# A change to a kernel

A Trainium2 kernel in Tile for eight cores. Each change is traced through the code before it is run; then its result is given, and at the end why.

## The inputs

From the reference program:

~~~python
kernel_name = 'mk_prb_d1_jaxref_r4_178328'
~~~

The reference program's inputs, by name, type and shape, before any split over the cores:

~~~text
L0_attn_x: bfloat16 [8, 512, 256]
L0_attn_w_kv_down: bfloat16 [256, 128]
L0_attn_w_kv_up: bfloat16 [128, 2048]
L0_attn_w_q: bfloat16 [256, 1024]
L0_attn_w_out: bfloat16 [1024, 256]
L0_ffn_gate_w: bfloat16 [8, 256]
L0_ffn_lb_bias: bfloat16 [8]
L0_ffn_expert_gate_w: bfloat16 [8, 128, 256]
L0_ffn_expert_up_w: bfloat16 [8, 128, 256]
L0_ffn_expert_down_w: bfloat16 [8, 256, 128]
L0_ffn_shared_gate_w: bfloat16 [256, 256]
L0_ffn_shared_up_w: bfloat16 [256, 256]
L0_ffn_shared_down_w: bfloat16 [256, 256]
~~~

## The kernel

This version passes the check below. Lines that stand in the diff are not repeated here, as marked.

~~~python
import ml_dtypes
import numpy as np
import concourse.bass as bass
import concourse.tile as tile
from concourse import mybir
F32 = mybir.dt.float32
F16 = mybir.dt.float16
BF = mybir.dt.bfloat16
ALU = mybir.AluOpType
ACTF = mybir.ActivationFunctionType
AX = mybir.AxisListType
P = 128
NEG = -1.0e30
ALL = [list(range(8))]
def _mask_factors():
    left = np.zeros((64, 2, 2, 128), np.float32)
    right = np.zeros((64, 2, 2, 64), np.float32)
    r = np.arange(64)
    c = np.arange(64)
    left[r, 0, 0, r] = 1.0
    right[:, 0, 0, :] = np.where(c[None, :] > r[:, None], NEG, 0.0)
    left[r[:63], 0, 1, 64 + r[:63]] = 1.0
    left[63, 0, 1, 0:64] = 1.0
    right[:, 0, 1, :] = np.where(c[None, :] > r[:, None], NEG, 0.0)
    right[63, 0, 1, :] = NEG
    left[r[1:], 1, 0, r[1:]] = 1.0
    left[0, 1, 0, 64:128] = 1.0
    right[:, 1, 0, :] = np.where(r[:, None] > c[None, :], NEG, 0.0)
    right[0, 1, 0, :] = NEG
    left[r, 1, 1, 64 + r] = 1.0
    right[:, 1, 1, :] = np.where(r[:, None] > c[None, :], NEG, 0.0)
# ... lines 32 to 39 stand in the diff
    with (
        tc.sbuf_pool(name="const", bufs=1) as cp,
        tc.sbuf_pool(name="work", bufs=2) as wp,
        tc.psum_pool(name="pu", bufs=3) as pu,
# ... lines 44 to 112 stand in the diff
            st = wp.tile([P, 6], F32, name="st")
            nc.vector.bn_stats(out=st[:], in_=x_sb[:, t, :])
# ... lines 115 to 140 stand in the diff
                for c in range(2):
# ... lines 142 to 251 stand in the diff
        def diag_mask(ps, w, npu, N):
            for j in range(npu):
                for f in range(2):
                    c0 = (j + 1) * N - P + f * 64
                    for par in range(2):
# ... lines 257 to 316 stand in the diff
                        h = g * 4 + hh
                        for kb in range(n):
                            nc.tensor.matmul(py[:, hh, :], pt[:, par, j, kb * P:(kb + 1) * P], vaug[:, kb, h, :],
                                             start=first, stop=(kb == n - 1), skip_group_check=True)
# ... lines 321 to 338 stand in the diff
            nc.vector.tensor_tensor(res[:], po[:], x_sb[:, qb, :], ALU.add)
            every = wp.tile([P, 8, 256], BF, name="every", bufs=4)
            with tc.collective(replica_groups=ALL, shared_outs=[every[:]], sems=1) as cc:
                (rs,) = cc.sems
# ... lines 343 to 359 stand in the diff
~~~

## The check

Each version is built for the chip and then run in the instruction-level simulator with its race detector on. The run must end, and the outputs must be finite and agree with the reference within bounds. A version can fail by a data race, a semaphore race, a deadlock, NaN or inf, wrong values, a read of memory that it has not written, or a refusal by the build. The simulator fills memory that was never written with NaN and refuses most reads of bytes that still belong to an earlier tile. Tile gives a tile its slot at its first write; tiles of one tag take their slots in the order in which the code first writes them, while other ready work may be reordered; a deadlock over slots is found when the kernel is built.

## Change 1, to the kernel above

~~~diff
--- before.py
+++ after.py
@@ -32,8 +32,20 @@
     both = np.concatenate([left.reshape(64, -1), right.reshape(64, -1)], axis=1)
     return np.concatenate([both, both], axis=0).astype(ml_dtypes.bfloat16)
 def input_shard_spec():
-    return {"L0_attn_x": (("core_a", "core_b", "hbm"), None, None)}
+    eight = ("core_a", "core_b", "hbm")
+    return {
+        "L0_attn_x": (eight, None, None),
+        "L0_ffn_expert_gate_w": (eight, None, None),
+        "L0_ffn_expert_up_w": (eight, None, None),
+        "L0_ffn_expert_down_w": (eight, None, None),
+        "L0_ffn_shared_gate_w": (eight, None),
+        "L0_ffn_shared_up_w": (eight, None),
+        "L0_ffn_shared_down_w": (eight, None),
+    }
 def kernel(tc: tile.TileContext, ins: dict, outs: list) -> None:
+    with tc.manual_schedule(engines={mybir.EngineType.PE}):
+        _body(tc, ins, outs)
+def _body(tc, ins, outs):
     nc = tc.nc
     out = outs[0]
     x_d = ins["L0_attn_x"]
@@ -44,69 +56,79 @@
         tc.psum_pool(name="pm", bufs=2) as pm,
     ):
         x_sb = cp.tile([P, 4, 256], BF, name="x_sb")
-        nc.sync.dma_start(out=x_sb[:], in_=x_d[0].rearrange("(t p) c -> p t c", p=P))
+        xr = x_d[0].rearrange("(t p) c -> p t c", p=P)
+        nc.sync.dma_start(out=x_sb[:, 0:2], in_=xr[:, 0:2])
+        nc.scalar.dma_start(out=x_sb[:, 2:4], in_=xr[:, 2:4])
         wd = cp.tile([P, 2, 128], BF, name="wd")
-        nc.scalar.dma_start(out=wd[:], in_=ins["L0_attn_w_kv_down"].rearrange("(k p) r -> p k r", p=P))
+        nc.sync.dma_start(out=wd[:], in_=ins["L0_attn_w_kv_down"].rearrange("(k p) r -> p k r", p=P))
+        gw = cp.tile([8, 256], BF, name="gw")
+        nc.scalar.dma_start(out=gw[:], in_=ins["L0_ffn_gate_w"][:, :])
+        wgu = cp.tile([P, 2, 256], BF, name="wgu")
+        nc.sync.dma_start(out=wgu[:, 0], in_=ins["L0_ffn_expert_gate_w"][0])
+        nc.scalar.dma_start(out=wgu[:, 1], in_=ins["L0_ffn_expert_up_w"][0])
+        wdn = cp.tile([P, 2, 128], BF, name="wdn")
+        nc.sync.dma_start(out=wdn[:], in_=ins["L0_ffn_expert_down_w"][0].rearrange("(b h) i -> h b i", b=2))
+        wsh = cp.tile([32, 3, 256], BF, name="wsh")
+        for k, nm in enumerate(("gate", "up", "down")):
+            nc.scalar.dma_start(out=wsh[:, k], in_=ins[f"L0_ffn_shared_{nm}_w"][:, :])
+        wq = cp.tile([P, 2, 1024], BF, name="wq")
+        nc.sync.dma_start(out=wq[:], in_=ins["L0_attn_w_q"].rearrange("(k p) r -> p k r", p=P))
         wup = cp.tile([P, 2048], BF, name="wup")
         nc.sync.dma_start(out=wup[:], in_=ins["L0_attn_w_kv_up"][:, :])
-        wq = cp.tile([P, 2, 1024], BF, name="wq")
-        nc.scalar.dma_start(out=wq[:], in_=ins["L0_attn_w_q"].rearrange("(k p) r -> p k r", p=P))
-        gw = cp.tile([8, 256], BF, name="gw")
-        nc.gpsimd.dma_start(out=gw[:], in_=ins["L0_ffn_gate_w"][:, :])
-        lb = cp.tile([1, 8], BF, name="lb")
-        nc.gpsimd.dma_start(out=lb[:], in_=ins["L0_ffn_lb_bias"].rearrange("(o e) -> o e", o=1))
-        eg = cp.tile([P, 8, 256], BF, name="eg")
-        nc.sync.dma_start(out=eg[:], in_=ins["L0_ffn_expert_gate_w"].rearrange("e i h -> i e h"))
-        eu = cp.tile([P, 8, 256], BF, name="eu")
-        nc.sync.dma_start(out=eu[:], in_=ins["L0_ffn_expert_up_w"].rearrange("e i h -> i e h"))
-        ed = cp.tile([P, 8, 2, 128], BF, name="ed")
-        nc.gpsimd.dma_start(out=ed[:], in_=ins["L0_ffn_expert_down_w"].rearrange("e (b h) i -> h e b i", b=2))
-        sg_w = cp.tile([P, 2, 256], BF, name="sg_w")
-        nc.sync.dma_start(out=sg_w[:], in_=ins["L0_ffn_shared_gate_w"].rearrange("(b i) h -> i b h", b=2))
-        su_w = cp.tile([P, 2, 256], BF, name="su_w")
-        nc.sync.dma_start(out=su_w[:], in_=ins["L0_ffn_shared_up_w"].rearrange("(b i) h -> i b h", b=2))
-        sd_w = cp.tile([P, 2, 256], BF, name="sd_w")
-        nc.gpsimd.dma_start(out=sd_w[:], in_=ins["L0_ffn_shared_down_w"].rearrange("(b h) i -> h b i", b=2))
+        lb = cp.tile([P, 8], BF, name="lb")
+        nc.vector.memset(lb[:], 0.0)
+        nc.sync.dma_start(out=lb[0:1, :], in_=ins["L0_ffn_lb_bias"].rearrange("(o e) -> o e", o=1))
+        cst = cp.tile([P, 4 * 192], BF, name="cst")
+        nc.sync.dma_start(out=cst[:], in_=nc.inline_tensor(_mask_factors(), name="mask_factors")[:, :])
         wo = cp.tile([P, 8, 256], BF, name="wo")
-        nc.gpsimd.dma_start(out=wo[:], in_=ins["L0_attn_w_out"].rearrange("(k p) c -> p k c", p=P))
+        nc.sync.dma_start(out=wo[:], in_=ins["L0_attn_w_out"].rearrange("(k p) c -> p k c", p=P))
+        warm = cp.tile([P, 512], BF, name="warm")
+        nc.vector.memset(warm[:], 0.0)
+        idb = cp.tile([P, P], BF, name="idb")
         id16 = cp.tile([P, P], F16, name="id16")
-        idb = cp.tile([P, P], BF, name="idb")
-        for t in (id16, idb):
+        for t in (idb, id16):
             nc.gpsimd.memset(t[:], 0.0)
             nc.gpsimd.affine_select(out=t[:], in_=t[:], compare_op=ALU.not_equal, fill=1.0, base=0,
                                     pattern=[[-1, P]], channel_multiplier=1)
-        cst = cp.tile([P, 4 * 192], BF, name="cst")
-        nc.gpsimd.dma_start(out=cst[:], in_=nc.inline_tensor(_mask_factors(), name="mask_factors")[:, :])
         m_l = cst[:, 0:512].rearrange("p (w f c) -> p w f c", w=2, f=2)
         m_r = cst[:, 512:768].rearrange("p (w f c) -> p w f c", w=2, f=2)
-        selh = cp.tile([P, 8, P], F16, name="selh")
-        nc.gpsimd.memset(selh[:], 0.0)
-        for b in (0, 64):
-            v = selh[b:b + 64]
-            nc.gpsimd.affine_select(out=v, in_=v, compare_op=ALU.not_equal, fill=1.0, base=0,
-                                    pattern=[[-1, 8], [0, P]], channel_multiplier=1)
-        sele = cp.tile([P, 8, P], BF, name="sele")
-        nc.vector.memset(sele[:], 0.0)
-        v = sele[0:64]
-        nc.gpsimd.affine_select(out=v, in_=v, compare_op=ALU.not_equal, fill=1.0, base=0,
-                                pattern=[[-1, 8], [0, P]], channel_multiplier=1)
-        ones1 = cp.tile([1, P], F32, name="ones1")
-        nc.vector.memset(ones1[:], 1.0)
-        ones1b = cp.tile([1, P], BF, name="ones1b")
-        nc.vector.memset(ones1b[:], 1.0)
-        onesc = cp.tile([P, 1], F32, name="onesc")
-        nc.vector.memset(onesc[:], 1.0)
-        tri = cp.tile([P, 8, 8], F32, name="tri")
-        nc.gpsimd.memset(tri[:], 0.0)
-        nc.gpsimd.affine_select(out=tri[:], in_=tri[:], compare_op=ALU.is_ge, fill=1.0, base=0,
-                                pattern=[[-1, 8], [1, 8]], channel_multiplier=0)
-        mneg = {}
+        mhalf = cp.tile([P, 4, 1], F32, name="mhalf")
+        nc.vector.memset(mhalf[:], -0.5)
+        onesm = cp.tile([P, P], F32, name="onesm")
+        nc.vector.memset(onesm[:], 1.0)
+        mneg = []
         for qb in range(4):
-            for g in range(4):
-                mneg[qb, g] = cp.tile([P, P], F16, name=f"mneg{qb}{g}")
-                nc.vector.memset(mneg[qb, g][:], 0.0)
-        vaug = cp.tile([P, 4, 16, 65], F16, name="vaug")
-        nc.gpsimd.memset(vaug[:, :, :, 64:65], 1.0)
+            mneg.append(cp.tile([P, P], F16, name=f"mneg{qb}"))
+            nc.vector.memset(mneg[qb][:], 0.0)
+        def warmup(n):
+            pwm = pu.tile([P, 2, 512], F32, name="pwm", tag="u")
+            for _ in range(n):
+                nc.tensor.matmul(pwm[:, 0, :], warm[:, 0:P], warm[:], start=True, stop=True)
+        warmup(7)
+        pwt = pm.tile([P, 960], BF, name="pwt", tag="m")
+        for k in range(2):
+            for c in range(2):
+                o = k * 256 + c * P
+                nc.tensor.transpose(pwt[:, o:o + P], wgu[:, k, c * P:(c + 1) * P], idb[:])
+        for b in range(2):
+            nc.tensor.transpose(pwt[:, 512 + b * P:512 + (b + 1) * P], wdn[:, b, :], idb[:])
+        for k in range(3):
+            for c in range(2):
+                o = 768 + k * 64 + c * 32
+                nc.tensor.transpose(pwt[:, o:o + 32], wsh[:, k, c * P:(c + 1) * P], idb[0:32, 0:32])
+        wown = cp.tile([P, 960], BF, name="wown")
+        nc.scalar.copy(out=wown[:], in_=pwt[:])
+        wall = cp.tile([P, 8, 960], BF, name="wall")
+        with tc.collective(replica_groups=ALL, shared_outs=[wall[:]], sems=1) as cc:
+            (rs,) = cc.sems
+            inc = cc.remote_dma_broadcast_einops(wall[:], wown[:], remote_sem=rs, repeat="R p f -> S p R f")
+            cc.wait_inc(rs, inc, acquire=[wall[:]])
+        gwT = cp.tile([P, 2, 8], BF, name="gwT")
+        pg = pm.tile([P, 2, 8], BF, name="pg", tag="m")
+        for c in range(2):
+            nc.tensor.transpose(pg[:, c, :], gw[:, c * P:(c + 1) * P], idb[0:8, 0:8])
+        nc.scalar.copy(out=gwT[:], in_=pg[:])
+        warmup(3)
         xnT = cp.tile([P, 2, 512], F16, name="xnT")
         mv = cp.tile([P, 4, 2], F32, name="mv")
         for t in range(4):
@@ -115,26 +137,56 @@
             nc.vector.bn_aggr(out=mv[:, t, :], in_=st[:])
         rstd = cp.tile([P, 4, 1], F32, name="rstd")
         vare = cp.tile([P, 4, 1], F32, name="vare")
-        mhalf = cp.tile([P, 4, 1], F32, name="mhalf")
-        nc.vector.memset(mhalf[:], -0.5)
         nc.vector.tensor_scalar(vare[:], mv[:, :, 1:2], 1e-5, None, ALU.add)
         nc.gpsimd.tensor_tensor(rstd[:], vare[:], mhalf[:], ALU.pow)
         xn = cp.tile([P, 4, 256], F16, name="xn")
-        pxt = pm.tile([P, 2, 512], F16, name="pxt", tag="m")
-        for t in range(4):
-            nc.vector.tensor_scalar(xn[:, t, :], x_sb[:, t, :], mv[:, t, 0:1], rstd[:, t, 0:1],
-                                    ALU.subtract, ALU.mult)
-            for c in range(2):
-                nc.tensor.transpose(pxt[:, c, t * P:(t + 1) * P], xn[:, t, c * P:(c + 1) * P], id16[:])
-        nc.vector.tensor_copy(out=xnT[:], in_=pxt[:])
+        for hf in range(2):
+            pxt = pm.tile([P, 2, 256], F16, name="pxt", tag="m")
+            for tt in range(2):
+                t = hf * 2 + tt
+                nc.vector.tensor_scalar(xn[:, t, :], x_sb[:, t, :], mv[:, t, 0:1], rstd[:, t, 0:1],
+                                        ALU.subtract, ALU.mult)
+                for c in range(2):
+                    nc.tensor.transpose(pxt[:, c, tt * P:(tt + 1) * P], xn[:, t, c * P:(c + 1) * P], id16[:])
+            if hf == 0:
+                nc.scalar.copy(out=xnT[:, :, 0:256], in_=pxt[:])
+            else:
+                nc.vector.tensor_copy(out=xnT[:, :, 256:512], in_=pxt[:])
+        sele = cp.tile([P, 8, P], BF, name="sele")
+        nc.vector.memset(sele[:], 0.0)
+        v = sele[0:64]
+        nc.gpsimd.affine_select(out=v, in_=v, compare_op=ALU.not_equal, fill=1.0, base=0,
+                                pattern=[[-1, 8], [0, P]], channel_multiplier=1)
+        tri = cp.tile([P, 8, 8], F32, name="tri")
+        nc.gpsimd.memset(tri[:], 0.0)
+        nc.gpsimd.affine_select(out=tri[:], in_=tri[:], compare_op=ALU.is_ge, fill=1.0, base=0,
+                                pattern=[[-1, 8], [1, 8]], channel_multiplier=0)
+        seln = cp.tile([P, 4, P], BF, name="seln")
+        nc.vector.memset(seln[:], 0.0)
+        selh = cp.tile([P, 8, P], F16, name="selh")
+        nc.vector.memset(selh[:], 0.0)
+        for b in (0, 64):
+            v = selh[b:b + 64]
+            nc.gpsimd.affine_select(out=v, in_=v, compare_op=ALU.not_equal, fill=1.0, base=0,
+                                    pattern=[[-1, 8], [0, P]], channel_multiplier=1)
+        vaug = cp.tile([P, 4, 16, 65], F16, name="vaug")
+        nc.vector.memset(vaug[:, :, :, 64:65], 1.0)
         latT = cp.tile([P, 512], F16, name="latT")
         pl = pm.tile([P, 512], F32, name="pl", tag="m")
         for c in range(2):
             nc.tensor.matmul(pl[:], wd[:, c, :], xnT[:, c, :], start=(c == 0), stop=(c == 1))
-        nc.scalar.copy(out=latT[:], in_=pl[:])
+        nc.vector.tensor_copy(out=latT[:], in_=pl[:])
+        plg = pm.tile([P, 4, 8], F32, name="plg", tag="m")
+        for t in range(4):
+            for c in range(2):
+                nc.tensor.matmul(plg[:, t, :], xnT[:, c, t * P:(t + 1) * P], gwT[:, c, :],
+                                 start=(t == 0 and c == 0), stop=False, skip_group_check=True)
+            nc.tensor.matmul(plg[:, t, :], sele[:, 0, :], lb[:], start=False, stop=True, skip_group_check=True)
+        sc = cp.tile([P, 4, 8], F32, name="sc")
+        nc.scalar.activation(out=sc[:], in_=plg[:], func=ACTF.Exp, scale=-1.0)
         qT = cp.tile([P, 8, 512], F16, name="qT")
         kT = cp.tile([P, 8, 512], F16, name="kT")
-        for i2 in range(4):
+        def q_unit(i2):
             pq = pu.tile([P, 2, 512], F32, name="pq", tag="u")
             for j in range(2):
                 i = i2 * 2 + j
@@ -142,110 +194,88 @@
                     nc.tensor.matmul(pq[:, j, :], wq[:, c, i * P:(i + 1) * P], xnT[:, c, :],
                                      start=(c == 0), stop=(c == 1))
             nc.scalar.mul(out=qT[:, i2 * 2:i2 * 2 + 2, :], in_=pq[:], mul=0.125)
+        def k_unit(i2):
             pk = pu.tile([P, 2, 512], F32, name="pk", tag="u")
             for j in range(2):
                 i = i2 * 2 + j
                 nc.tensor.matmul(pk[:, j, :], wup[:, i * P:(i + 1) * P], latT[:], start=True, stop=True)
-            nc.scalar.copy(out=kT[:, i2 * 2:i2 * 2 + 2, :], in_=pk[:])
-        for t in range(4):
+            if i2 % 2:
+                nc.scalar.copy(out=kT[:, i2 * 2:i2 * 2 + 2, :], in_=pk[:])
+            else:
+                nc.vector.tensor_copy(out=kT[:, i2 * 2:i2 * 2 + 2, :], in_=pk[:])
+        def v_unit(t):
             pv = pu.tile([P, 16, 64], F32, name="pv", tag="u")
             for j in range(2):
                 nc.tensor.matmul(pv[:, j * 8:(j + 1) * 8, :], latT[:, t * P:(t + 1) * P],
                                  wup[:, 1024 + j * 512:1024 + (j + 1) * 512], start=True, stop=True)
-            nc.vector.tensor_copy(out=vaug[:, t, :, 0:64], in_=pv[:])
-        gwT = cp.tile([P, 2, 8], BF, name="gwT")
-        pg = pm.tile([P, 2, 8], BF, name="pg", tag="m")
-        for c in range(2):
-            nc.tensor.transpose(pg[:, c, :], gw[:, c * P:(c + 1) * P], idb[0:8, 0:8])
-        nc.vector.tensor_copy(out=gwT[:], in_=pg[:])
-        plg = pm.tile([P, 4, 8], F32, name="plg", tag="m")
-        for t in range(4):
-            for c in range(2):
-                nc.tensor.matmul(plg[:, t, :], xnT[:, c, t * P:(t + 1) * P], gwT[:, c, :],
-                                 start=(t == 0 and c == 0), stop=False, skip_group_check=True)
-            nc.tensor.matmul(plg[:, t, :], ones1b[:], lb[:], start=False, stop=True, skip_group_check=True)
-        sc = cp.tile([P, 4, 8], F32, name="sc")
-        nc.scalar.activation(out=sc[:], in_=plg[:], func=ACTF.Exp, scale=-1.0)
-        nc.vector.tensor_scalar(sc[:], sc[:], 1.0, None, ALU.add)
-        nc.vector.reciprocal(out=sc[:], in_=sc[:])
-        sj = sc[:, :, None, :].to_broadcast([P, 4, 8, 8])
-        si = sc[:, :, :, None].to_broadcast([P, 4, 8, 8])
-        gt = cp.tile([P, 4, 8, 8], F32, name="gt")
-        eq = cp.tile([P, 4, 8, 8], F32, name="eq")
-        for t in range(4):
-            nc.vector.tensor_tensor(gt[:, t], sj[:, t], si[:, t], ALU.is_gt)
-            nc.vector.tensor_tensor(eq[:, t], sj[:, t], si[:, t], ALU.is_equal)
-            nc.gpsimd.tensor_tensor(eq[:, t], eq[:, t], tri[:], ALU.mult)
-        nc.gpsimd.tensor_tensor(gt[:], gt[:], eq[:], ALU.add)
-        rank = cp.tile([P, 4, 8], F32, name="rank")
-        nc.vector.tensor_reduce(out=rank[:], in_=gt[:], axis=AX.X, op=ALU.add)
-        stat = cp.tile([P, 4, 16], F32, name="stat")
-        sel = stat[:, :, 8:16]
-        nc.vector.tensor_scalar(sel, rank[:], 2.0, None, ALU.is_lt)
-        ws = cp.tile([P, 4, 8], F32, name="ws")
-        nc.vector.tensor_tensor(ws[:], sc[:], sel, ALU.mult)
-        tsum = cp.tile([P, 4], F32, name="tsum")
-        nc.vector.tensor_reduce(out=tsum[:], in_=ws[:], axis=AX.X, op=ALU.add)
-        nc.vector.tensor_scalar(tsum[:], tsum[:], 1e-8, None, ALU.add)
-        nc.vector.reciprocal(out=tsum[:], in_=tsum[:])
-        nc.vector.tensor_tensor(stat[:, :, 0:8], ws[:], tsum[:, :, None].to_broadcast([P, 4, 8]), ALU.mult)
-        psn = pm.tile([1, 16], F32, name="psn", tag="m")
-        for t in range(4):
-            nc.tensor.matmul(psn[:], onesc[:], stat[:, t, :], start=(t == 0), stop=(t == 3))
-        smine = cp.tile([1, 16], F32, name="smine")
-        nc.vector.tensor_copy(out=smine[:], in_=psn[:])
-        sall = cp.tile([1, 8, 16], F32, name="sall")
-        with tc.collective(replica_groups=ALL, shared_outs=[sall[:]], sems=1) as cc:
-            (rs,) = cc.sems
-            inc = cc.remote_dma_broadcast_einops(sall[:], smine[:], remote_sem=rs, repeat="R p f -> S p R f")
-            cc.wait_inc(rs, inc, acquire=[sall[:]])
-        seln = cp.tile([P, 4, P], BF, name="seln")
-        nc.gpsimd.memset(seln[:], 0.0)
-        nc.vector.tensor_scalar(seln[:, :, 0:8], sel, 1.0, -NEG, ALU.subtract, ALU.mult)
-        pst = pm.tile([P, 4, P], BF, name="pst", tag="m")
-        for t in range(4):
-            nc.tensor.transpose(pst[:, t, :], seln[:, t, :], idb[:])
+            nc.scalar.copy(out=vaug[:, t, :, 0:64], in_=pv[:])
+        def router_a():
+            nc.vector.tensor_scalar(sc[:], sc[:], 1.0, None, ALU.add)
+            nc.vector.reciprocal(out=sc[:], in_=sc[:])
+            sj = sc[:, :, None, :].to_broadcast([P, 4, 8, 8])
+            si = sc[:, :, :, None].to_broadcast([P, 4, 8, 8])
+            gt = cp.tile([P, 4, 8, 8], F32, name="gt")
+            eq = cp.tile([P, 4, 8, 8], F32, name="eq")
+            for t in range(4):
+                nc.vector.tensor_tensor(eq[:, t], sj[:, t], si[:, t], ALU.is_equal)
+                nc.gpsimd.tensor_tensor(eq[:, t], eq[:, t], tri[:], ALU.mult)
+                nc.vector.tensor_tensor(gt[:, t], sj[:, t], si[:, t], ALU.is_gt)
+            nc.vector.tensor_tensor(gt[:], gt[:], eq[:], ALU.add)
+            rank = cp.tile([P, 4, 8], F32, name="rank")
+            nc.vector.tensor_reduce(out=rank[:], in_=gt[:], axis=AX.X, op=ALU.add)
+            stat = cp.tile([P, 4, 16], F32, name="stat")
+            sel = stat[:, :, 8:16]
+            nc.vector.tensor_scalar(sel, rank[:], 2.0, None, ALU.is_lt)
+            nc.vector.tensor_scalar(seln[:, :, 0:8], sel, 1.0, -NEG, ALU.subtract, ALU.mult)
+            ws = cp.tile([P, 4, 8], F32, name="ws")
+            nc.vector.tensor_tensor(ws[:], sc[:], sel, ALU.mult)
+            tsum = cp.tile([P, 4], F32, name="tsum")
+            nc.vector.tensor_reduce(out=tsum[:], in_=ws[:], axis=AX.X, op=ALU.add)
+            nc.vector.tensor_scalar(tsum[:], tsum[:], 1e-8, None, ALU.add)
+            nc.vector.reciprocal(out=tsum[:], in_=tsum[:])
+            nc.vector.tensor_tensor(stat[:, :, 0:8], ws[:], tsum[:, :, None].to_broadcast([P, 4, 8]), ALU.mult)
+            return stat
         selT = cp.tile([P, 512], BF, name="selT")
-        nc.vector.tensor_copy(out=selT[:], in_=pst[:].rearrange("p t q -> p (t q)"))
-        gT = cp.tile([P, 10, 2, P], BF, name="gT")
-        uT = cp.tile([P, 10, 2, P], BF, name="uT")
-        dT = cp.tile([P, 10, 2, P], BF, name="dT")
-        for dst, src in ((gT, eg), (uT, eu), (dT, None)):
-            pt = pu.tile([P, 8, 2, P], BF, name="pt", tag="u")
+        sall = cp.tile([P, 8, 16], F32, name="sall")
+        dws = cp.tile([P, 8, 256], BF, name="dws")
+        def router_b(stat):
+            pst = pm.tile([P, 4, P], BF, name="pst", tag="m")
+            for t in range(4):
+                nc.tensor.transpose(pst[:, t, :], seln[:, t, :], idb[:])
+            nc.vector.tensor_copy(out=selT[:], in_=pst[:].rearrange("p t q -> p (t q)"))
+            psn = pm.tile([P, 16], F32, name="psn", tag="m")
+            for t in range(4):
+                nc.tensor.matmul(psn[:], onesm[:], stat[:, t, :], start=(t == 0), stop=(t == 3))
+            smine = cp.tile([P, 16], F32, name="smine")
+            nc.vector.tensor_copy(out=smine[:], in_=psn[:])
+            with tc.collective(replica_groups=ALL, shared_outs=[sall[:]], sems=1) as cc:
+                (rs,) = cc.sems
+                inc = cc.remote_dma_broadcast_einops(sall[:], smine[:], remote_sem=rs, repeat="R p f -> S p R f")
+                cc.wait_inc(rs, inc, acquire=[sall[:]])
+        def wmean():
+            tot = cp.tile([P, 16], F32, name="tot")
+            nc.vector.tensor_reduce(out=tot[:], in_=sall[:].rearrange("p r f -> p f r"), axis=AX.X, op=ALU.add)
+            cnt = cp.tile([P, 8], F32, name="cnt")
+            nc.vector.tensor_scalar(cnt[:], tot[:, 8:16], 1.0, None, ALU.max)
+            nc.vector.reciprocal(out=cnt[:], in_=cnt[:])
+            wm = cp.tile([P, 8], F32, name="wm")
+            nc.vector.tensor_tensor(wm[:], tot[:, 0:8], cnt[:], ALU.mult)
             for e in range(8):
-                for c in range(2):
-                    s = ed[:, e, c, :] if src is None else src[:, e, c * P:(c + 1) * P]
-                    nc.tensor.transpose(pt[:, e, c, :], s, idb[:])
-            nc.vector.tensor_copy(out=dst[:, 0:8], in_=pt[:])
-        pt = pu.tile([P, 3, 2, 2, P], BF, name="pts", tag="u")
-        for b in range(2):
-            for c in range(2):
-                nc.tensor.transpose(pt[:, 0, b, c, :], sg_w[:, b, c * P:(c + 1) * P], idb[:])
-                nc.tensor.transpose(pt[:, 1, b, c, :], su_w[:, b, c * P:(c + 1) * P], idb[:])
-                nc.tensor.transpose(pt[:, 2, b, c, :], sd_w[:, c, b * P:(b + 1) * P], idb[:])
-        for k, dst in enumerate((gT, uT, dT)):
-            nc.vector.tensor_copy(out=dst[:, 8:10], in_=pt[:, k])
-        pw = pm.tile([P, 8, 16], F32, name="pw", tag="m")
-        nc.tensor.matmul(pw[:], ones1[:], sall[:].rearrange("o r f -> o (r f)"), start=True, stop=True)
-        tot = cp.tile([P, 16], F32, name="tot")
-        nc.vector.tensor_reduce(out=tot[:], in_=pw[:].rearrange("p r f -> p f r"), axis=AX.X, op=ALU.add)
-        cnt = cp.tile([P, 8], F32, name="cnt")
-        nc.vector.tensor_scalar(cnt[:], tot[:, 8:16], 1.0, None, ALU.max)
-        nc.vector.reciprocal(out=cnt[:], in_=cnt[:])
-        wm = cp.tile([P, 8], F32, name="wm")
-        nc.vector.tensor_tensor(wm[:], tot[:, 0:8], cnt[:], ALU.mult)
-        dws = cp.tile([P, 10, 256], BF, name="dws")
-        for e in range(8):
-            nc.gpsimd.tensor_scalar(dws[:, e, :], dT[:, e].rearrange("p b h -> p (b h)"), wm[:, e:e + 1], 1.0, ALU.mult, ALU.mult)
+                nc.gpsimd.tensor_scalar(dws[:, e, :], wall[:, e, 512:768], wm[:, e:e + 1], 1.0, ALU.mult, ALU.mult)
         hT = cp.tile([P, 10, 512], BF, name="hT")
-        for e in (8, 9, 0, 1, 2, 3, 4, 5, 6, 7):
+        def ffn_w(e, k, c):
+            if e < 8:
+                return wall[:, e, k * 256 + c * P:k * 256 + (c + 1) * P]
+            b = e - 8
+            return wall[:, 4 * b:4 * b + 4, 768 + k * 64 + c * 32:768 + k * 64 + (c + 1) * 32]
+        def ffn_unit(e):
             pf = pu.tile([P, 2, 512], F32, name="pf", tag="u")
             for c in range(2):
-                nc.tensor.matmul(pf[:, 0, :], gT[:, e, c, :], xnT[:, c, :], start=(c == 0), stop=(c == 1 and e >= 8))
+                nc.tensor.matmul(pf[:, 0, :], ffn_w(e, 0, c), xnT[:, c, :], start=(c == 0), stop=(c == 1 and e >= 8))
             if e < 8:
                 nc.tensor.matmul(pf[:, 0, :], sele[:, e, :], selT[:], start=False, stop=True)
             for c in range(2):
-                nc.tensor.matmul(pf[:, 1, :], uT[:, e, c, :], xnT[:, c, :], start=(c == 0), stop=(c == 1))
+                nc.tensor.matmul(pf[:, 1, :], ffn_w(e, 1, c), xnT[:, c, :], start=(c == 0), stop=(c == 1))
             sgl = wp.tile([P, 512], BF, name="sgl", bufs=3)
             nc.scalar.activation(out=sgl[:], in_=pf[:, 0, :], func=ACTF.Silu)
             nc.vector.tensor_tensor(hT[:, e, :], sgl[:], pf[:, 1, :], ALU.mult)
@@ -257,60 +287,62 @@
                         b = par * 64
                         nc.tensor.matmul(ps[:, par, c0:c0 + 64], m_l[b:b + 64, w, f, :], m_r[b:b + 64, w, f, :],
                                          start=False, stop=True, skip_group_check=True)
-        def stage_a(qb, g):
+        def units(qb, g):
+            npu = 1 if qb >= 2 else 2
+            return [(g * 2 + u * npu, npu) for u in range(2 // npu)]
+        def s_unit(qb, pr0, npu):
             N = (qb + 1) * P
-            mn = mneg[qb, g]
-            npu = 1 if qb >= 2 else 2
-            for u in range(2 // npu):
-                pr0 = g * 2 + u * npu
-                ps = pu.tile([P, 2, 512], F32, name="ps", tag="u")
-                for j in range(npu):
-                    i = pr0 + j
+            ps = pu.tile([P, 2, 512], F32, name="ps", tag="u")
+            for j in range(npu):
+                i = pr0 + j
+                for par in range(2):
+                    b = par * 64
+                    nc.tensor.matmul(ps[:, par, j * N:(j + 1) * N], qT[b:b + 64, i, qb * P:(qb + 1) * P],
+                                     kT[b:b + 64, i, 0:N], start=(j == 0), stop=False, skip_group_check=True)
+            diag_mask(ps, 0, npu, N)
+            nc.vector.tensor_reduce(
+                out=mneg[qb][:].rearrange("p (a i) -> p a i", a=2)[:, :, pr0:pr0 + npu],
+                in_=ps[:, :, 0:npu * N].rearrange("p a (j n) -> p a j n", j=npu),
+                axis=AX.X, op=ALU.max, negate=True)
+        mTs = {}
+        def mt(qb):
+            pmt = pm.tile([P, P], F16, name="pmt", tag="m")
+            nc.tensor.transpose(pmt[:], mneg[qb][:], id16[:])
+            mTs[qb] = cp.tile([P, P], F16, name=f"mT{qb}")
+            nc.vector.tensor_copy(out=mTs[qb][:], in_=pmt[:])
+        pts = {}
+        def st_unit(qb, pr0, npu):
+            N = (qb + 1) * P
+            n = qb + 1
+            mT = mTs[qb]
+            ps = pu.tile([P, 2, 512], F32, name="pst2", tag="u")
+            for j in range(npu):
+                i = pr0 + j
+                for par in range(2):
+                    b = par * 64
+                    nc.tensor.matmul(ps[:, par, j * N:(j + 1) * N].rearrange("p (k q) -> p k q", k=n),
+                                     selh[b:b + 64, i, :],
+                                     mT[b:b + 64, None, :].to_broadcast([64, n, P]),
+                                     start=(j == 0), stop=False, skip_group_check=True)
+                for kb in range(n):
                     for par in range(2):
                         b = par * 64
-                        nc.tensor.matmul(ps[:, par, j * N:(j + 1) * N], qT[b:b + 64, i, qb * P:(qb + 1) * P],
-                                         kT[b:b + 64, i, 0:N], start=(j == 0), stop=False, skip_group_check=True)
-                diag_mask(ps, 0, npu, N)
-                nc.vector.tensor_reduce(
-                    out=mn[:].rearrange("p (a i) -> p a i", a=2)[:, :, pr0:pr0 + npu],
-                    in_=ps[:, :, 0:npu * N].rearrange("p a (j n) -> p a j n", j=npu),
-                    axis=AX.X, op=ALU.max, negate=True)
-            pmt = pm.tile([P, P], F16, name="pmt", tag="m")
-            nc.tensor.transpose(pmt[:], mn[:], id16[:])
-            mT = wp.tile([P, P], F16, name="mT", bufs=3)
-            nc.vector.tensor_copy(out=mT[:], in_=pmt[:])
-            return mT
-        def stage_b(qb, g, mT, yT):
-            N = (qb + 1) * P
+                        nc.tensor.matmul(ps[:, par, j * N + kb * P:j * N + (kb + 1) * P],
+                                         kT[b:b + 64, i, kb * P:(kb + 1) * P],
+                                         qT[b:b + 64, i, qb * P:(qb + 1) * P],
+                                         start=False, stop=(kb < n - 1), skip_group_check=True)
+            diag_mask(ps, 1, npu, N)
+            pt = wp.tile([P, 2, npu, N], F16, name=f"pt{qb}", bufs=4)
+            nc.scalar.activation(out=pt[:], in_=ps[:, :, 0:npu * N].rearrange("p a (j n) -> p a j n", j=npu),
+                                 func=ACTF.Exp)
+            pts[qb, pr0] = pt
+        yns = {}
+        def pv_group(qb, g):
             n = qb + 1
-            npu = 1 if qb >= 2 else 2
-            pys = []
-            for u in range(2 // npu):
-                pr0 = g * 2 + u * npu
-                ps = pu.tile([P, 2, 512], F32, name="pst2", tag="u")
-                for j in range(npu):
-                    i = pr0 + j
-                    for par in range(2):
-                        b = par * 64
-                        nc.tensor.matmul(ps[:, par, j * N:(j + 1) * N].rearrange("p (k q) -> p k q", k=n),
-                                         selh[b:b + 64, i, :],
-                                         mT[b:b + 64, None, :].to_broadcast([64, n, P]),
-                                         start=(j == 0), stop=False, skip_group_check=True)
-                    for kb in range(n):
-                        for par in range(2):
-                            b = par * 64
-                            nc.tensor.matmul(ps[:, par, j * N + kb * P:j * N + (kb + 1) * P],
-                                             kT[b:b + 64, i, kb * P:(kb + 1) * P],
-                                             qT[b:b + 64, i, qb * P:(qb + 1) * P],
-                                             start=False, stop=(kb < n - 1), skip_group_check=True)
-                diag_mask(ps, 1, npu, N)
-                pt = wp.tile([P, 2, npu, N], F16, name=f"pt{qb}", bufs=3)
-                nc.scalar.activation(out=pt[:], in_=ps[:, :, 0:npu * N].rearrange("p a (j n) -> p a j n", j=npu),
-                                     func=ACTF.Exp)
-                pys.append((pr0, pt))
             py = pm.tile([P, 4, 65], F32, name="py", tag="m")
             first = True
-            for pr0, pt in pys:
+            for pr0, npu in units(qb, g):
+                pt = pts[qb, pr0]
                 for j in range(npu):
                     for par in range(2):
                         hh = (pr0 + j - g * 2) * 2 + par
@@ -321,18 +353,29 @@
                             first = False
             rc = wp.tile([P, 4, 1], F32, name="rc")
             nc.vector.reciprocal(out=rc[:], in_=py[:, :, 64:65])
-            yn = wp.tile([P, 4, 64], F16, name="yn")
+            yn = wp.tile([P, 4, 64], F16, name="yn", bufs=3)
             nc.vector.tensor_tensor(yn[:], py[:, :, 0:64], rc[:].to_broadcast([P, 4, 64]), ALU.mult)
+            yns[qb, g] = yn
+        yTs = {}
+        def yt_group(qb, g):
+            if g == 0:
+                yTs[qb] = wp.tile([P, 8, P], F16, name="yT")
             pyt = pm.tile([P, 2, P], F16, name="pyt", tag="m")
-            ynf = yn[:].rearrange("p h d -> p (h d)")
+            ynf = yns[qb, g][:].rearrange("p h d -> p (h d)")
             for k in range(2):
                 nc.tensor.transpose(pyt[:, k, :], ynf[:, k * P:(k + 1) * P], id16[:])
-            nc.scalar.copy(out=yT[:, 2 * g:2 * g + 2, :], in_=pyt[:])
-        def stage_c(qb, yT):
+            nc.scalar.copy(out=yTs[qb][:, 2 * g:2 * g + 2, :], in_=pyt[:])
+        def stage_c(qb):
+            yT = yTs[qb]
             po = pm.tile([P, 256], F32, name="po", tag="m")
             for e in range(10):
-                dw = dws[:, e, :] if e < 8 else dT[:, e].rearrange("p b h -> p (b h)")
-                nc.tensor.matmul(po[:], hT[:, e, qb * P:(qb + 1) * P], dw, start=(e == 0), stop=False)
+                if e < 8:
+                    dw = dws[:, e, :]
+                    o = po[:]
+                else:
+                    dw = wall[:, :, 768 + 128 + (e - 8) * 32:768 + 128 + (e - 7) * 32]
+                    o = po[:].rearrange("p (r h) -> p r h", r=8)
+                nc.tensor.matmul(o, hT[:, e, qb * P:(qb + 1) * P], dw, start=(e == 0), stop=False)
             for i in range(8):
                 nc.tensor.matmul(po[:], yT[:, i, :], wo[:, i, :], start=False, stop=(i == 7))
             res = wp.tile([P, 256], BF, name="res", bufs=4)
@@ -343,17 +386,55 @@
                 inc = cc.remote_dma_broadcast_einops(every[:], res[:], remote_sem=rs, repeat="R p f -> S p R f")
                 cc.wait_inc(rs, inc, acquire=[every[:]])
             nc.sync.dma_start(out=out[:, qb * P:(qb + 1) * P, :].rearrange("r p c -> p r c"), in_=every[:])
-        steps = [(qb, g) for qb in (3, 2, 1, 0) for g in range(4)]
-        yTs = {}
-        pend = None
-        for qb, g in steps + [(None, None)]:
-            if qb is not None:
-                mT = stage_a(qb, g)
+        groups = [(qb, g) for qb in (3, 2, 1, 0) for g in range(4)]
+        s_next = [0]
+        def s_group():
+            if s_next[0] < 16:
+                qb, g = groups[s_next[0]]
+                s_next[0] += 1
+                return [lambda pr0=pr0, npu=npu: s_unit(qb, pr0, npu) for pr0, npu in units(qb, g)]
+            return []
+        q_unit(0)
+        k_unit(0)
+        stat = router_a()
+        q_unit(1)
+        k_unit(1)
+        for f in s_group():
+            f()
+        q_unit(2)
+        k_unit(2)
+        for f in s_group():
+            f()
+        q_unit(3)
+        k_unit(3)
+        router_b(stat)
+        ffn_order = [8, 9, 0, 1, 2, 3, 4, 5, 6, 7]
+        for r in range(5):
+            if r < 4:
+                v_unit(r)
+            ffn_unit(ffn_order[2 * r])
+            if r:
+                for f in s_group():
+                    f()
+            ffn_unit(ffn_order[2 * r + 1])
+            if r == 1:
+                wmean()
+        for t in range(16 + 2):
+            if t < 16:
+                qb, g = groups[t]
                 if g == 0:
-                    yTs[qb] = wp.tile([P, 8, P], F16, name="yT")
-            if pend is not None:
-                q0, g0, m0 = pend
-                stage_b(q0, g0, m0, yTs[q0])
-                if g0 == 3:
-                    stage_c(q0, yTs[q0])
-            pend = (qb, g, mT) if qb is not None else None
+                    mt(qb)
+                a = [lambda pr0=pr0, npu=npu: st_unit(qb, pr0, npu) for pr0, npu in units(qb, g)]
+                b = s_group()
+                while a or b:
+                    if a:
+                        a.pop(0)()
+                    if b:
+                        b.pop(0)()
+            if t >= 2:
+                q0, g0 = groups[t - 2]
+                yt_group(q0, g0)
+            if 1 <= t <= 16:
+                pv_group(*groups[t - 1])
+            if t >= 2 and groups[t - 2][1] == 3:
+                stage_c(groups[t - 2][0])
~~~

### Trace

Step 1, the hunks in order.
- Shard spec: the expert and shared weights are split over eight cores on dim 0. `kernel` wraps `_body` in `manual_schedule` for PE.
- Loads: x is split in two; new `wgu`, `wdn`, `wsh`; `lb` becomes [128,8]. `mneg` becomes four tiles.
- New `warm`, `warmup`, `pwt` (tag m), `wown`, `wall` and a collective; the `gwT` work moves up.
- `pxt` becomes two halves; `sele`, `tri`, `seln`, `selh` and `vaug` move or change engine; `plg` uses `sele` and `lb`.
- Units become functions. The router is split in two; `psn` becomes [128,16] and `sall` [128,8,16]; `dws` has 8 experts.
- FFN weights come from `wall` through `ffn_w`.
- `s_unit`, `mt`, `st_unit`, `pv_group`, `yt_group` and `stage_c` replace the stages; `pt` has 4 buffers and `yn` 3. A new driver follows.

Step 2, new inputs. Each core holds one expert: `ins["L0_ffn_expert_gate_w"][0]` is [128,256] and fills `wgu[:, 0]`; up likewise. Down [256,128] goes to `wdn[h, b, i]`, [128,2,128]. Shared matrices of 256 rows give 32 rows per core, matching `wsh` [32,3,256]. Does rank R hold expert R? The spec uses the same axes tuple as x, and the output line `out[:, ...].rearrange("r p c -> p r c")` stores slot r of `every` as row r. The passing version therefore already equates shard index with slot index.

Step 3, `pwt`. 960 bf16 is 1920 bytes, inside one 2048-byte bank. Gate transposes fill columns 0 and 128, up 256 and 384, down 512 and 640; the shared ones start at 768, 800, 832, 864, 896, 928 and end at 960. No gap remains for `scalar.copy` to read unwritten. Each output has 128 partitions. The shared transposes have K=32 with `idb[0:32, 0:32]`, output [128,32]. Could different row tiles collide in this bank? All operands start at partition 0; a K=128 transpose also occupies rows 0 to 31, so no disjoint row tiles meet. Widths are even and 4-byte aligned, so the word-pair rule for 2-byte transposes holds.

Step 4, the `wall` indices. `repeat="R p f -> S p R f"` puts rank R's 960 columns in `wall[:, R]`. `ffn_w(3, 1, 1)` is `wall[:, 3, 384:512]`: up, second half of h, [h, i]. Right. `ffn_w(9, 0, 1)` has b=1 and gives `wall[:, 4:8, 800:832]`: ranks 4 to 7, 32 hidden rows each, hidden 128 to 255 in order. In `stage_c`, e=9 takes `wall[:, :, 928:960]`: partition i in the upper half, 8 by 32 output channels, with `po` viewed as (r h). Channel r*32+h is what rank r holds. `dws` reads 512:768, the down weight [i, (b h)]. Values agree with the old `dT`.

Is the stationary operand [128, 4, 32], outer step 960, legal? It has 128 columns; the Trainium skill's SBUF page says later dims are element steps along the partition, encoded as step/count pairs, and 960 fits 16 bits. Whether the builder's shape test takes a three-dim stationary operand is not shown; it stays a residual risk.

Step 5, router. `sele[:, 0, :]` is one only on row 0, so its product with `lb` adds `lb[0]` to every row. `lb` is memset whole before the DMA to row 0, so rows 1 to 127 hold zeros, not NaN. `plg` clears its bank only at t=0, c=0; later columns find clear bits and overwrite, then accumulate. `seln` is memset whole, then 0:8 is written in `router_a`, before the transposes of `router_b`. `onesm` [128,128] makes every row of `psn` the token sum, so `sall` on each partition holds all ranks' sums and `wmean` reduces r directly. The removed `pw` broadcast is replaced in full.

Step 6, maxima. `mneg[qb]` gathers all eight pairs. Are they complete when `mt(qb)` runs? Two groups run before the FFN, four in r=1..4: six, so qb=3 is done at t=0. Iterations 0 to 3 add four: ten by t=4, where qb=2 needs eight. By t=8 fourteen are done and twelve needed; at t=12 all sixteen. Column a*64+pr becomes partition par*64+pr, and `selh[b:b+64, i, :]` has its one at row i. The lambdas bind pr0 and npu; qb in `s_group` is local, and the driver's lambdas run in the same trip. No late binding reaches the wrong block.

Step 7, slots under fixed PE order. PSUM: `pu` 3 slots of 2 banks plus `pm` 2 of 1 make 8. Could PE stand on a slot whose release follows it on PE?
- Tag u: every tile's readers are DVE or ACT operations needing only that tile and earlier results. Both `pwm` tiles have no reader and end with their own matmuls.
- Tag m: order pwt, pg, pxt, pxt, pl, plg, pst, psn, then per trip pmt, pyt, py, po. Each is evacuated by DVE or ACT. `pyt` for t-2 needs `yn` from a `py` written a trip earlier.
- `pt3`: at t=1 two new tiles join the two of t=0, four in all, then `pv_group(t=0)` frees two; at t=2 the next two fit. At qb=0 there is one per trip.
- `yn`: at most two live of three. `yT`: first written in `yt_group` at g=0, read by `stage_c` after g=3; two slots suffice.
No cycle appears.

Step 8, PE waits on remote data. FFN units need `wall`, whose source `wown` depends only on loads, `idb` and the first transposes, which PE issues early. `sall` needs `router_b`, ahead of `ffn_unit`. `wmean` is emitted at r=1 and `dws` is first read at t=5 in `stage_c`. Every core runs the same order, and in it each send comes ahead of the work that waits for its arrivals, so no cycle of waits arises. Sources `wown` and `smine` and targets `wall` and `sall` each sit in a bufs=1 pool under their own name, so no reuse races a remote write.

Step 9, PSUM row tiles in attention. With b=0 and b=64 the writes go to `ps[:, par]`, and each par half is 2 KiB, its own bank. The two row tiles therefore never share a bank, in `s_unit`, `st_unit` or `diag_mask`. In `st_unit` only `j == 0` starts; for npu=2 the second column range finds clear bits. `pf[:, 0]` and `pf[:, 1]` are also separate banks.

Step 10, engines. No GPSIMD operation touches PSUM: it reads SBUF tiles, among them `wall`, `eq`, `tri`, `vare`. The memsets moved to vector write SBUF. `vaug` columns 0:64 come from ACT and 64 from the memset, both ahead of `pv_group`.

Step 11, weighing. No fault was met. The riskiest new access is the three-dim stationary slice of `wall` across four ranks; its bytes are closed by `cc.wait_inc(rs, inc, acquire=[wall[:]])`, and its order by step 4. What remains is builder acceptance of that operand, and of the fixed PE order around collectives. The forecast is a pass.

Verdict before the run: it passes the check (chance of passing: 82 in 100).

### Result

The version was refused by the build.

~~~text
AssertionError: matmul: the stationary operand (lhsT) lowers to [[7680, 128], [960, 4], [1, 32]], which must be a [K, M] pattern with exactly one free dimension (got 3 dims including the partition dim); slice or rearrange lhsT so its free dims merge (the compiler back end: "RHS AP can only have one free dimension")
~~~

## Trying a fix

The refused stationary operand has strides 7680, 960 and 1: `wall` is [P, 8, 960], so 8*960 is its partition step and 960 its rank step. Counts 4 and 32 come from the `e >= 8` return of `ffn_w`, four ranks by 32 columns, added by the change for the shared gate and up weights. The gap of 960 cannot merge with the run of 32, so two free dims remain where the builder admits one. Step 4 had left this acceptance open. The repair here lays each 128 columns side by side. Packing after the broadcast leaves the one collective and expert slices untouched. The shared down slice in `stage_c` is the moving operand, which may keep two free dims, as `mT`'s broadcast does; no other printed stationary slice has two.

~~~diff
--- before.py
+++ after.py
@@ -268,5 +268,5 @@
                 return wall[:, e, k * 256 + c * P:k * 256 + (c + 1) * P]
             b = e - 8
-            return wall[:, 4 * b:4 * b + 4, 768 + k * 64 + c * 32:768 + k * 64 + (c + 1) * 32]
+            return wshg[:, k * 2 + c, b * P:(b + 1) * P]
         def ffn_unit(e):
             pf = pu.tile([P, 2, 512], F32, name="pf", tag="u")
@@ -409,4 +409,8 @@
         k_unit(3)
         router_b(stat)
+        wshg = cp.tile([P, 4, 256], BF, name="wshg")
+        for kc in range(4):
+            nc.vector.tensor_copy(out=wshg[:, kc, :].rearrange("p (r i) -> p r i", r=8),
+                                  in_=wall[:, :, 768 + kc * 32:768 + (kc + 1) * 32])
         ffn_order = [8, 9, 0, 1, 2, 3, 4, 5, 6, 7]
         for r in range(5):
~~~

Each shared stationary slice becomes 128 adjacent columns; rank 4b starts at column 128b, so hidden order is kept. The four VectorE copies follow the acquired `wall`, whose sources precede them on every core, so no cycle arises. `wshg` adds 2048 bytes per partition in a one-buffer pool. The remaining risk is a fault the build stopped short of, in the two-dim moving slice, fixed PE order or collectives. Chance of passing: 80 in 100.

The patched version passed the check.

The run confirms that the build accepts the packed operand and that the outputs agree; the patched version was not run on a chip. The patch cures the fault for the check. It gives up reading the shared gate and up weights straight from `wall`: four copies and 2048 bytes per partition are added, and the first two FFN units wait for copies. The loop could also stand right after the `wall` collective, as its operands exist there.

## Why change 1 failed

The deciding rule comes from the message: outside DoubleRow, a matmul's stationary operand must lower to a `[K, M]` pattern with exactly one free dimension, whatever the access encoding could hold. Before the change, `gT[:, e, c, :]` and `uT[:, e, c, :]` were used here. Both took 128 adjacent elements from tiles filled after the transposes, so the limit was never touched.

On a chip. The build refuses this version, so no program exists and nothing reaches a chip.

The trace in hindsight. Step 4 reached the deciding operand and asked whether "the stationary operand [128, 4, 32], outer step 960" was legal. It answered from the general encoding of later dims on the SBUF page. What an operand pattern can encode does not settle what a matmul accepts as its stationary operand. The step left "a residual risk". Step 11 wrote "No fault was met" and offered `cc.wait_inc(rs, inc, acquire=[wall[:]])`, which orders the bytes and says nothing of the shape. It still named builder acceptance of the operand as open, and forecast a pass.

The printed code showed the novelty: the earlier `gT[:, e, c, :]` and the `e < 8` branch both give one contiguous run of 128, while the `e >= 8` branch steps 960 between runs of 32. The slice of `wall` in `stage_c` also steps 960, but as the moving operand, and the patched version keeps it.

Step 7 also lists `pmt` and `po` as per trip. `mt(qb)` runs only when `g == 0`, and `stage_c` only when the group is 3.

To carry over. When a change alters how a matmul's stationary operand is sliced, write out its step and count pairs and check that the free dims merge into one. A pattern that the encoding can hold, over bytes that are correctly ordered, can still be refused in that position.
